# A change to a kernel

A Trainium2 kernel in raw Bass. Each change is traced through the code before it is run; then its result is given, and at the end why.

## The inputs

From the reference program:

~~~python
kernel_name = 'mk_gnn_ffn_d1_gnn_r8_ca4a8a'
~~~

The reference program's inputs, by name, type and shape:

~~~text
x: float32 [6250, 256]
src: int32 [106250]
dst: int32 [106250]
L0_gnn_W1: float32 [256, 256]
L0_gnn_a_src1: float32 [4, 64]
L0_gnn_a_dst1: float32 [4, 64]
L0_gnn_b1: float32 [256]
L0_gnn_W2: float32 [256, 256]
L0_gnn_a_src2: float32 [1, 256]
L0_gnn_a_dst2: float32 [1, 256]
L0_gnn_b2: float32 [256]
L0_ffn_Wr: float32 [256, 8]
L0_ffn_br: float32 [8]
L0_ffn_W1: float32 [8, 256, 256]
L0_ffn_b1: float32 [8, 256]
L0_ffn_g1: float32 [8, 256]
L0_ffn_be1: float32 [8, 256]
L0_ffn_m1: float32 [8, 256]
L0_ffn_v1: float32 [8, 256]
L0_ffn_W2: float32 [8, 256, 256]
L0_ffn_b2: float32 [8, 256]
L0_ffn_g2: float32 [8, 256]
L0_ffn_be2: float32 [8, 256]
L0_ffn_m2: float32 [8, 256]
L0_ffn_v2: float32 [8, 256]
L0_ffn_Wo: float32 [8, 256, 256]
L0_ffn_bo: float32 [8, 256]
~~~

## The kernel

This version passes the check below. Parts that the changes do not touch are left out, as marked.

~~~python
from contextlib import ExitStack
import numpy as np
import concourse.bass as bass
from concourse import mybir
F32 = mybir.dt.float32
F32R = mybir.dt.float32r
BF16 = mybir.dt.bfloat16
I32 = mybir.dt.int32
ALU = mybir.AluOpType
ACT = mybir.ActivationFunctionType
AX = mybir.AxisListType
P = 128
LN_EPS = 1e-5
BN_EPS = 1e-3
SLOPE = 0.2
BATCH = 8
UNIT = 4
BODY = 80
RING = 40
RING2 = 20
PARTS = 3
GT = 4
SUM_TILES = 16
def build_program(nc, x, src, dst, gnn, ffn, out):
    N, F = x.shape
    E = src.shape[0]
    NT = -(-N // P)
    LAST = N - (NT - 1) * P
    ET = -(-E // P)
    EG = -(-ET // P)
    STEPS = -(-(ET + NT - 1) // BODY) * BODY
    ITERS = STEPS // BODY
    NB = BODY // BATCH
    RB = RING // BATCH
    KC = F // P
    HEADS = [gnn[0]["a_src"].shape[0], gnn[1]["a_src"].shape[0]]
    HMAX = max(HEADS)
    ROW = F + 2 * HMAX
    X = ffn["Wr"].shape[1]
    TB = 7
    assert NT % TB == 0 and N == (NT - 1) * P + LAST and KC == 2
    SC = STEPS // 2
    SG = -(-STEPS // P)
    rows_dram = [nc.dram_tensor(f"node_rows_{l}", [NT * P, F + 2 * H], F32, kind="Internal").ap()
                 for l, H in enumerate(HEADS)]
    place_dram = nc.dram_tensor("edge_places", [STEPS, P], BF16, kind="Internal").ap()
    with ExitStack() as whole:
        def sb(name, shape, dt=F32):
            return whole.enter_context(nc.sbuf_tensor(name, shape, dt))
        ps = whole.enter_context(nc.psum_tensor("ps", [P, 8, 512], F32))
        ident = sb("ident", [P, P])
        lane = sb("lane", [P, P])
# ... lines 53 to 55 left out
        edge_place = sb("edge_place", [P, STEPS])
# ... lines 57 to 62 left out
        with ExitStack() as first:
            acc = first.enter_context(nc.sbuf_tensor("acc", [P, NT, ROW], F32))
            w_aug = first.enter_context(nc.sbuf_tensor("w_aug", [P, 2, KC, F + 2 * HMAX], F32))
# ... lines 66 to 70 left out
def prepare(nc, g):
    P_, E, ET, EG, STEPS, SC, SG, NT, F, KC, HMAX, HEADS = (
        P, g["E"], g["ET"], g["EG"], g["STEPS"], g["SC"], g["SG"], g["NT"], g["F"], g["KC"], g["HMAX"], g["HEADS"])
    ps, ident, acc, bias_rows = g["ps"], g["ident"], g["acc"], g["bias_rows"]
    lane, part_iota, w_aug = g["lane"], g["part_iota"], g["w_aug"]
    TABLE = 2 * STEPS // BATCH
# ... lines 77 to 80 left out
    with ExitStack() as ctx:
        def sb(name, shape, dt=F32):
            return ctx.enter_context(nc.sbuf_tensor(name, shape, dt))
        def sem(name):
            return ctx.enter_context(nc.semaphore(name))
# ... lines 86 to 95 left out
        before = sb("before", [P, EG])
# ... lines 97 to 107 left out
        places = sb("places", [P, SG, P], BF16)
# ... lines 109 to 124 left out
        def _(sp):
# ... lines 126 to 145 left out
            sp.dma_start(g["place_dram"][0:(SG - 1) * P, :].rearrange("(g q) p -> q g p", q=P),
                         places[:, 0:SG - 1, :]).then_inc(s_places, 16)
            sp.dma_start(g["place_dram"][(SG - 1) * P:STEPS, :], places[0:rest, SG - 1, :]).then_inc(s_places, 16)
            sp.wait_ge(s_places, 32)
        @block.gpsimd
# ... lines 151 to 169 left out
        def _(dve):
            done = [0]
            def then(ins):
                done[0] += 1
                ins.then_inc(s_v, 1)
                dve.wait_ge(s_v, done[0])
            then(nc.vector.memset(acc[:, :, :], 1.0))
# ... lines 177 to 220 left out
                nc.vector.scalar_tensor_tensor(g["edge_place"][:, cols], step_iota[:, cols], -float(P),
                                               ps[:, 2 + c, 0:SC], ALU.mult, ALU.add)
# ... lines 223 to 271 left out
def transform(nc, g, layer):
    N, F, NT, LAST, KC, ROW, TB, HMAX = (g[k] for k in ("N", "F", "NT", "LAST", "KC", "ROW", "TB", "HMAX"))
    H = g["HEADS"][layer]
    C = F // H
    ps, ident, acc, bias_rows, w_aug, scores = (g[k] for k in ("ps", "ident", "acc", "bias_rows", "w_aug", "scores"))
    x, rows_dram = g["x"], g["rows_dram"][layer]
    with ExitStack() as ctx:
        def sb(name, shape, dt=F32):
            return ctx.enter_context(nc.sbuf_tensor(f"{name}{layer}", shape, dt))
        def sem(name):
            return ctx.enter_context(nc.semaphore(f"{name}{layer}"))
# ... lines 283 to 310 left out
        R = NT // TB
        tail_rows = LAST
        @block.sync
        def _(sp):
            if layer == 0:
                def load(i, last=False):
                    for j in range(TB):
                        sp.wait_ge(s_xn, i * TB + j + 1)
                        if last and j == TB - 1:
                            sp.dma_start(inp[0:tail_rows, j, :], x[(NT - 1) * P:N, :]).then_inc(s_in[j], 16)
                        else:
                            sp.dma_start(inp[:, j, :], x[bass.ds((i * TB + j) * P, P), :]).then_inc(s_in[j], 16)
                with sp.Fori(0, R - 1) as i:
                    load(i)
                load(R - 1, last=True)
        @block.gpsimd
        def _(pool):
            def store(i):
                pool.wait_ge(s_row, (i + 1) * TB)
                pool.wait_ge(s_sco, (i + 1) * TB)
                nc.gpsimd.tensor_copy(acc[:, bass.ds(i * TB, TB), F + H:F + 2 * H],
                                      scores[:, bass.ds(i * TB, TB), 0:H]).then_inc(s_asco, 1)
                pool.wait_ge(s_asco, i + 1)
                pool.dma_start(rows_dram.rearrange("(n p) c -> p n c", p=P)[:, bass.ds(i * TB, TB), :],
                               acc[:, bass.ds(i * TB, TB), 0:F + 2 * H]).then_inc(s_store, 16)
            with pool.Fori(0, R) as i:
                if layer == 1:
# ... lines 338 to 359 left out
        def _(dve):
# ... lines 361 to 366 left out
            def tile_products(i, j):
                n = i * TB + j
                dve.wait_ge(s_tr, n + 1)
                nc.vector.tensor_copy(xT[:, j % 2, :, :],
                                      ps[:, j % 2, 0:KC * P].rearrange("p (k q) -> p k q", k=KC)).then_inc(s_xT, 1)
                dve.wait_ge(s_mm, n + 1)
                nc.vector.tensor_copy(scores[:, bass.ds(n, 1), 0:2 * H],
                                      ps[:, 4 + j % 2, 0:2 * H].unsqueeze(1)).then_inc(s_sco, 1)
            def body(i, last=False):
                if layer == 0:
                    for j in range(TB):
                        dve.wait_ge(s_in[j], i * 16 + 16)
                        dve.sem_inc(s_turn, 1)
                        nc.vector.bn_stats(stats[:, j, :], inp[:, j, :]).then_inc(s_c, 1)
                    for j in range(TB):
                        dve.wait_ge(s_c, i * (TB + 1) + j + 1)
                        dve.sem_inc(s_turn, 1)
                        ins = nc.vector.bn_aggr(mv[:, j, :], stats[:, j, :])
                    ins.then_inc(s_var, 1)
                    dve.wait_ge(s_std, i + 1)
                    nc.vector.reciprocal(rstd[:, :, :], rstd[:, :, :]).then_inc(s_c, 1)
                    dve.wait_ge(s_c, (i + 1) * (TB + 1))
                    for j in range(TB):
                        nc.vector.tensor_scalar(xn[:, j, :], inp[:, j, :], mv[:, j, 0:1], rstd[:, j, :],
                                                ALU.subtract, ALU.mult).then_inc(s_xn, 1)
                else:
                    H0 = g["HEADS"][0]
                    C0 = F // H0
                    sums = acc[:, bass.ds(i * TB, TB), 0:F + H0].rearrange("p n (h c) -> p n h c", h=H0)
                    nc.vector.reciprocal(zinv[:, :, 0:H0], sums[:, :, :, C0]).then_inc(s_c, 1)
                    dve.wait_ge(s_c, i * 3 + 1)
                    for j in range(TB):
                        one = acc[:, bass.ds(i * TB + j, 1), 0:F + H0].rearrange("p a (h c) -> p (a h) c", h=H0)
                        ins = nc.vector.tensor_tensor(
                            inp[:, j, :].rearrange("p (h c) -> p h c", h=H0), one[:, :, 0:C0],
                            zinv[:, j, 0:H0].unsqueeze(2).to_broadcast([P, H0, C0]), ALU.mult)
                    ins.then_inc(s_c, 1)
                    dve.wait_ge(s_pool, i + 1)
                    nc.vector.tensor_scalar(neg[:, :, :], pos[:, :, :], 0.0, None, ALU.min).then_inc(s_c, 1)
                    dve.wait_ge(s_act, i + 1)
                    nc.vector.tensor_scalar(pos[:, :, :], pos[:, :, :], 0.0, -1.0, ALU.max, ALU.add
                                            ).then_inc(s_std, 1)
                    dve.wait_ge(s_std, i + 1)
                    nc.vector.tensor_copy(acc[:, bass.ds(i * TB, TB), F:F + 1],
                                          ones_col[:, :].unsqueeze(1).to_broadcast([P, TB, 1]))
                    for j in range(TB):
                        nc.vector.tensor_tensor(xn[:, j, :], neg[:, j, :], pos[:, j, :], ALU.add).then_inc(s_xn, 1)
                for j in range(TB):
                    tile_products(i, j)
# ... lines 416 to 424 left out
            def transposes(i, j):
                pe.wait_ge(s_xn, TB + i * TB + j + 1)
                for k in range(KC):
                    mm = nc.tensor.transpose(ps[:, j % 2, k * P:(k + 1) * P], xn[:, j, k * P:(k + 1) * P], ident[:, :])
                mm.then_inc(s_tr, 1)
            def product(i, j):
                pe.wait_ge(s_xT, i * TB + j + 1)
                for k in range(KC):
                    nc.tensor.matmul(ps[:, 2 + j % 2, 0:F], xT[:, j % 2, k, :],
                                     w_aug[:, layer, k, 0:F], start=k == 0, stop=k == KC - 1)
                for k in range(KC):
                    mm = nc.tensor.matmul(ps[:, 4 + j % 2, 0:2 * H], xT[:, j % 2, k, :],
                                          w_aug[:, layer, k, F:F + 2 * H], start=k == 0, stop=k == KC - 1)
                mm.then_inc(s_mm, 1)
# ... lines 439 to 444 left out
def guards(nc, g, layer, sb, sem):
    NT, HMAX = g["NT"], g["HMAX"]
    H = g["HEADS"][layer]
    M = 2 * H
# ... lines 449 to 460 left out
    def on_gpsimd(pool):
        pool.wait_ge(s_top_p, 1)
        nc.gpsimd.partition_all_reduce(top[:, :], top_p[:, :], P, bass.bass_isa.ReduceOp.max).then_inc(s_top, 1)
    def on_scalar(act):
        act.wait_ge(s_self, 1)
        nc.scalar.activation(self_w[:, :, :], self_e[:, :, :], ACT.Exp).then_inc(s_selfw, 1)
    def on_vector(dve):
        done = [0]
        def then(ins):
            done[0] += 1
            ins.then_inc(s_c, 1)
            dve.wait_ge(s_c, done[0])
        nc.vector.tensor_reduce(top_p[:, :], scores[:, :, 0:H].rearrange("p n h -> p h n"), AX.X, ALU.max
# ... lines 474 to 485 left out
        parts = table[:, :, :].rearrange("p n (m q) -> p n m q", q=PARTS)
# ... lines 487 to 493 left out
def edge_parts(nc, g, layer, sb, sem, table, s_table, sums, ring_slots, node_of):
    F, NT, ITERS = g["F"], g["NT"], g["ITERS"]
    H = g["HEADS"][layer]
    W = F + H
    ROW = F + 2 * H
    M = 2 * H
    NB = BODY // BATCH
    RU = ring_slots // UNIT
    NU = BODY // UNIT
    BU = BATCH // UNIT
    GROUP = BODY // 2
    GB = GROUP // BATCH
    assert NU % RU == 0
    ps = g["ps"]
    edge_src, edge_place, step_node, step_bank = g["edge_src"], g["edge_place"], g["step_node"], g["step_bank"]
    batch_nodes = g["batch_nodes"][node_of]
    rows_dram = g["rows_dram"][layer]
    LASTB = ITERS * NB - 1
    ring = sb("gathered_rows", [P, ring_slots, ROW])
    idx = sb("gather_index", [P, 2, GROUP], I32)
    onehot_t = sb("onehot_t", [P, 2, BATCH * P], BF16)
    onehot = sb("onehot", [P, 2, BATCH, P])
    place_now = sb("place_now", [P, 2, BATCH])
# ... lines 517 to 520 left out
    weight = sb("weight", [P, 2, BATCH, H])
# ... lines 522 to 530 left out
    s_adm = sem("adm_summed")
# ... lines 532 to 534 left out
    s_oh = sem("onehot_ready")
    s_wt = sem("weighted")
# ... lines 537 to 539 left out
    s_zero = sem("zeros_set")
    def slots_of(unit):
        return ring[:, unit % RU * UNIT:(unit % RU + 1) * UNIT, :]
    class Parts:
        sums_added = s_add
        @staticmethod
        def sync_batch(sp, i, jb):
            b = i * NB + jb
            sp.wait_ge(s_rows_free, b + 1)
            sp.sem_inc(s_sp_turn, 1)
            rows = g["place_dram"][bass.ds(b * BATCH, BATCH), :].rearrange("s p -> (s p)")
            sp.dma_start(onehot_t[:, jb % 2, :], rows.partition_broadcast(P)).then_inc(s_prow[jb % 2], 16)
        @staticmethod
        def gpsimd_batch(pool, i, jb):
# ... lines 554 to 556 left out
            for j in range(BATCH):
                step = jb * BATCH + j
                if j % UNIT == 0:
                    pool.wait_ge(s_prod, i * NU + step // UNIT + 1)
                    pool.sem_inc(s_turn, 1)
                nc.gpsimd.indirect_dma_start(
                    ring[:, step % ring_slots, :], None, rows_dram,
                    bass.IndirectOffsetOnAxis(idx[:, step // GROUP % 2, step % GROUP:step % GROUP + 1], 0)
                ).then_inc(s_gath[step // UNIT % RU], 16)
        @staticmethod
        def scalar_start(act):
            nc.scalar.activation(idx[:, 0, :], edge_src[:, 0:GROUP], ACT.Copy).then_inc(s_idx, 1)
        @staticmethod
        def scalar_batch(act, i, jb):
            nj = (jb + 1) % NB
            b1 = i * NB + jb + 1
            if H == 1:
                nc.scalar.activation(place_now[:, nj % 2, :], edge_place[:, bass.ds(b1 * BATCH, BATCH)], ACT.Copy)
            act.wait_ge(s_scores, b1 + 1)
            nc.scalar.activation(weight[:, nj % 2, :, :], e_less[:, nj % 2, :, :], ACT.Exp).then_inc(s_w, 1)
        @staticmethod
        def scalar_index(act, i, jb, last):
            if jb % GB == 0 and not (last and jb + GB == NB):
                half = jb // GB + 1
                group = i * (NB // GB) + half
                act.wait_ge(s_prod, (group - 1) * (GROUP // UNIT) + RU)
                nc.scalar.activation(idx[:, half % 2, :], edge_src[:, bass.ds(group * GROUP, GROUP)],
                                     ACT.Copy).then_inc(s_idx, 1)
        @staticmethod
        def scalar_first(act):
            if H == 1:
                nc.scalar.activation(place_now[:, 0, :], edge_place[:, 0:BATCH], ACT.Copy)
            act.wait_ge(s_scores, 1)
            nc.scalar.activation(weight[:, 0, :, :], e_less[:, 0, :, :], ACT.Exp).then_inc(s_w, 1)
        @staticmethod
        def vector_start(dve):
            nc.vector.memset(zero_w[:, :], 0.0).then_inc(s_zero, 1)
            nc.vector.memset(zero_r[:, :], 0.0).then_inc(s_zero, 1)
            dve.sem_inc(s_rows_free, 2)
        @staticmethod
        def prepare_piece(dve, i, jb, piece):
            b = i * NB + jb
            h = jb % 2
            if piece == 0:
                dve.wait_ge(s_prow[h], (i * (NB // 2) + jb // 2 + 1) * 16)
                nc.vector.tensor_scalar(onehot_t[:, h, :], onehot_t[:, h, :], g["part_iota"][:, 0:1], None,
                                        ALU.is_equal).then_inc(s_oht, 1)
            if piece == 2 and H > 1:
                places = edge_place[:, bass.ds(b * BATCH, BATCH)]
                nc.vector.tensor_tensor(onehot[:, h, :, :],
                                        g["lane"][:, :].unsqueeze(1).to_broadcast([P, BATCH, P]),
                                        places.unsqueeze(2).to_broadcast([P, BATCH, P]), ALU.is_equal
                                        ).then_inc(s_oh, 1)
            if piece == 4:
                dve.wait_ge(s_admp, b + 1)
                dve.sem_inc(s_rows_free, 1)
                nc.vector.tensor_reduce(
                    adm[:, h, :, :],
                    ps[:, 4, 0:BATCH * M * PARTS].rearrange("p (s m q) -> p s m q", s=BATCH, q=PARTS),
                    AX.X, ALU.add).then_inc(s_adm, 1)
                dve.wait_ge(s_adm, b + 1)
                for u in range(BU):
                    unit = jb * BU + u
                    dve.wait_ge(s_gath[unit % RU], (i * (NU // RU) + unit // RU + 1) * 16 * UNIT)
                    ins = nc.vector.tensor_tensor(
                        e_sum[:, h, u * UNIT:(u + 1) * UNIT, :], slots_of(unit)[:, :, F + H:F + 2 * H],
                        adm[:, h, u * UNIT:(u + 1) * UNIT, 0:H], ALU.add)
                ins.then_inc(s_e, 1)
            if piece == 5:
                dve.wait_ge(s_e, 2 * b + 1)
                nc.vector.scalar_tensor_tensor(e_leaky[:, h, :, :], e_sum[:, h, :, :], SLOPE, e_sum[:, h, :, :],
                                               ALU.mult, ALU.max).then_inc(s_e, 1)
            if piece == 6:
                dve.wait_ge(s_e, 2 * b + 2)
                nc.vector.tensor_tensor(e_less[:, h, :, :], e_leaky[:, h, :, :], adm[:, h, :, H:M], ALU.subtract
                                        ).then_inc(s_scores, 1)
            if piece == 7:
                dve.wait_ge(s_w, b + 1)
                if H == 1:
                    for j in range(BATCH):
                        ins = nc.vector.tensor_scalar(onehot[:, h, j, :], g["lane"][:, :],
                                                      place_now[:, h, j:j + 1], weight[:, h, j, :],
                                                      ALU.is_equal, ALU.mult)
                    ins.then_inc(s_wt, 1)
                else:
                    first = jb * BATCH % ring_slots
                    w_rows = ring[:, first:first + BATCH, 0:W].rearrange("p s (h c) -> p s h c", h=H)
                    nc.vector.tensor_tensor(w_rows, w_rows, weight[:, h, :, :].unsqueeze(3).to_broadcast(
                        [P, BATCH, H, W // H]), ALU.mult).then_inc(s_wt, 1)
        @staticmethod
        def add_batch(dve, i, jb, which, state):
            b = i * NB + jb
            if which == 0:
                _, state["nodes"] = nc.values_load_multi_w_load_instructions(
                    batch_nodes[:, bass.ds(b * 2, 2)], engines=[dve.engine], min_val=0,
                    max_val=sums.shape[1] - 1,
                    skip_runtime_bounds_check_because="prepare() keeps it to the node tiles")
                dve.wait_ge(s_prod, (b + 1) * BU + RU)
            if not (isinstance(i, int) and b == 0 and which == 0):
                dve.wait_ge(s_add, 2 * b + which)
            tile = sums[:, bass.ds(state["nodes"][which], 1), 0:W].rearrange("p a c -> p (a c)")
            nc.vector.tensor_tensor(tile, ps[:, 2 * (jb % 2) + which, 0:W], tile, ALU.add).then_inc(s_add, 1)
        @staticmethod
        def vector_first(dve):
            for piece in range(8):
                Parts.prepare_piece(dve, 0, 0, piece)
        @staticmethod
        def vector_piece(dve, i, j, last, state):
            jb, piece = j // BATCH, j % BATCH
            if piece in (2, 3) and not (isinstance(i, int) and i == 0 and jb == 0):
                Parts.add_batch(dve, i if jb else i - 1, (jb - 1) % NB, piece - 2, state)
            if not (last and jb == NB - 1):
                Parts.prepare_piece(dve, i if jb + 1 < NB else i + 1, (jb + 1) % NB, piece)
        @staticmethod
        def vector_last(dve, state):
            for which in (0, 1):
                Parts.add_batch(dve, ITERS - 1, NB - 1, which, state)
        @staticmethod
        def tensor_start(pe):
            pe.sem_inc(s_prod, RU)
            pe.wait_ge(s_table, 1)
            pe.wait_ge(s_zero, 2)
        @staticmethod
        def node_products(pe, i, jb):
            b = i * NB + jb
            _, nodes = nc.values_load_multi_w_load_instructions(
                step_node[0:1, bass.ds(b * BATCH, BATCH)], engines=[pe.engine], min_val=0, max_val=NT - 1,
                skip_runtime_bounds_check_because="prepare() keeps it to the node tiles")
            pe.wait_ge(s_oht, b + 1)
            for j in range(BATCH):
                mm = nc.tensor.matmul(ps[:, 4, j * M * PARTS:(j + 1) * M * PARTS],
                                      onehot_t[:, jb % 2, j * P:(j + 1) * P],
                                      table[:, bass.ds(nodes[j], 1), 0:M * PARTS].rearrange("p a c -> p (a c)"),
                                      start=True, stop=True)
            mm.then_inc(s_admp, 1)
        @staticmethod
        def tensor_step(pe, i, j, last, state):
            jb, q = j // BATCH, j % BATCH
            b = i * NB + jb
            first_bank = 2 * (jb % 2)
            if q == 0:
                _, state["banks"] = nc.values_load_multi_w_load_instructions(
                    step_bank[0:1, bass.ds(b * BATCH, BATCH)], engines=[pe.engine], min_val=0, max_val=1,
                    skip_runtime_bounds_check_because="a comparison's outcome")
                if not isinstance(i, int) or b >= 2:
                    pe.wait_ge(s_add, 2 * b - 2)
                nc.tensor.matmul(ps[:, first_bank + 1, 0:W], zero_w[:, :], zero_r[:, 0:W], start=True, stop=False,
                                 skip_group_check=True)
                if H > 1:
                    pe.wait_ge(s_oh, b + 1)
                pe.wait_ge(s_wt, b + 1)
            bank = ps[:, first_bank, 0:W] if q == 0 else \
                ps[:, bass.ds(state["banks"][q] + first_bank, 1), 0:W].rearrange("p a c -> p (a c)")
            mm = nc.tensor.matmul(bank, onehot[:, jb % 2, q, :], ring[:, (jb * BATCH + q) % ring_slots, 0:W],
                                  start=q == 0, stop=q == BATCH - 1, skip_group_check=True)
            if q % UNIT == UNIT - 1:
                mm.then_inc(s_prod, 1)
            if q == 1 and not (last and jb == NB - 1):
                Parts.node_products(pe, i if jb + 1 < NB else i + 1, (jb + 1) % NB)
    return Parts
def first_edges(nc, g):
    F, NT, ITERS, HEADS = g["F"], g["NT"], g["ITERS"], g["HEADS"]
    H = HEADS[0]
    W = F + H
    acc = g["acc"]
    NB = BODY // BATCH
    with ExitStack() as ctx:
        def sb(name, shape, dt=F32):
            return ctx.enter_context(nc.sbuf_tensor(f"{name}0", shape, dt))
        def sem(name):
            return ctx.enter_context(nc.semaphore(f"{name}0"))
        table, self_w, s_table, guard_pool, guard_act, guard_dve = guards(nc, g, 0, sb, sem)
        parts = edge_parts(nc, g, 0, sb, sem, table, s_table, acc, RING, "all")
        s_loops = sem("loops_weighted")
        block = ctx.enter_context(nc.Block())
        def loop(eng, body):
            body(0, False)
            with eng.Fori(1, ITERS - 1) as i:
                body(i, False)
            body(ITERS - 1, True)
        @block.sync
        def _(sp):
            def body(i, last):
                for jb in range(NB):
                    parts.sync_batch(sp, i, jb)
            loop(sp, body)
        @block.gpsimd
        def _(pool):
            guard_pool(pool)
            def body(i, last):
                for jb in range(NB):
                    parts.gpsimd_batch(pool, i, jb)
            loop(pool, body)
        @block.scalar
        def _(act):
            parts.scalar_start(act)
            guard_act(act)
            parts.scalar_first(act)
            def body(i, last):
                for jb in range(NB):
                    if not (last and jb == NB - 1):
                        parts.scalar_batch(act, i, jb)
                    parts.scalar_index(act, i, jb, last)
            loop(act, body)
        @block.vector
        def _(dve):
# ... lines 763 to 766 left out
            nc.vector.tensor_tensor(loops, loops, self_w[:, :, :].unsqueeze(3).to_broadcast(
                [P, NT, H, W // H]), ALU.mult).then_inc(s_loops, 1)
            parts.vector_first(dve)
            dve.wait_ge(s_loops, 1)
            def body(i, last):
                for j in range(BODY):
                    parts.vector_piece(dve, i, j, last, state)
# ... lines 774 to 776 left out
        def _(pe):
            state = {}
            parts.tensor_start(pe)
            parts.node_products(pe, 0, 0)
            def body(i, last):
                for j in range(BODY):
                    parts.tensor_step(pe, i, j, last, state)
            loop(pe, body)
def edges_and_mixture(nc, g):
    N, F, NT, LAST, KC, X, ITERS = (g[k] for k in ("N", "F", "NT", "LAST", "KC", "X", "ITERS"))
# ... lines 787 to 789 left out
    W = F + 1
    NB = BODY // BATCH
    TOK = GT * P
    GROUPS = (NT - 1) // GT
    assert NT - 1 == GROUPS * GT and GROUPS + 1 >= ITERS
    PRE_STEPS = 24
    PRE = 6
    with ExitStack() as ctx:
        def sb(name, shape, dt=F32):
            return ctx.enter_context(nc.sbuf_tensor(f"m_{name}", shape, dt))
        def sem(name):
            return ctx.enter_context(nc.semaphore(f"m_{name}"))
# ... lines 802 to 829 left out
        def xr_half(half, tiles):
            return xr[:, bass.ds(half, 1), 0:tiles, :].rearrange("p a n f -> p (a n) f")
        assert TOK == KC * F
        table, self_w, s_table, guard_pool, guard_act, guard_dve = guards(nc, g, 1, sb, sem)
        parts = edge_parts(nc, g, 1, sb, sem, table, s_table, sums, RING2, "ring")
# ... lines 835 to 852 left out
        CH = 2 * KC * X
        NSM = 2 * 5 * KC * X + 3 + KC - 1
        NW = 3 * X
        def products_of(tiles):
            yield "hidden", 0, 0, 0, 7
            yield "hidden", 0, 0, 1, 5
            for e in range(X):
                yield "hidden", 1, e, 0, 5
                yield "hidden", 1, e, 1, 6
                if e + 1 < X:
                    yield "hidden", 0, e + 1, 0, 7
                    yield "hidden", 0, e + 1, 1, 5
                yield "output", 2, e, 0, 6
                if tiles > 2:
                    yield "output", 2, e, 1, 7
        slots = list(products_of(GT))
        SLOTS = len(slots)
        hidden = [(m, e, c) for kind, m, e, c, _ in slots if kind == "hidden"]
        rank = {k: n for n, k in enumerate(hidden)}
        def step_of(k):
            if k < 0:
                return PRE_STEPS * (k + PRE) // PRE
            return PRE_STEPS + (BODY - PRE_STEPS) * k // SLOTS
        def outputs_before(grp, tiles, e, c):
            return grp * 2 * X + e * (2 if tiles > 2 else 1) + c
        def slots_of_group(tiles):
            return len(list(products_of(tiles)))
        def schedule(eng, edge, ffn_part):
            def iteration(i, edges, group, tiles, last=False):
                for k in range(-PRE, SLOTS if tiles != 1 else slots_of_group(1)):
                    ffn_part(i, group, tiles, k)
                    if edges:
                        for j in range(step_of(k), step_of(k + 1)):
                            edge(i, j, last)
# ... lines 887 to 908 left out
            def edge(i, j, last):
                jb = j // BATCH + 2
                if j % BATCH == 0 and not (last and jb >= NB):
                    parts.sync_batch(sp, i + jb // NB, jb % NB)
            def load_group(grp, tiles):
                if tiles == 1:
                    sp.dma_start(xr[0:LAST, GROUPS % 2, 0, :], x[(NT - 1) * P:N, :]).then_inc(s_x, 16)
                    sp.dma_start(own[:, 0:1, :], rows_dram[(NT - 1) * P:NT * P, :].rearrange(
                        "(n p) c -> p n c", p=P)).then_inc(s_own, 16)
                else:
                    sp.dma_start(xr_half(grp % 2, GT), x[bass.ds(grp * TOK, TOK), :].rearrange(
                        "(n p) f -> p n f", p=P)).then_inc(s_x, 16)
                    sp.dma_start(own[:, :, :], rows_dram[bass.ds(grp * TOK, TOK), :].rearrange(
                        "(n p) c -> p n c", p=P)).then_inc(s_own, 16)
# ... lines 923 to 959 left out
        def _(pool):
            guard_pool(pool)
            def body(i):
                for jb in range(NB):
                    parts.gpsimd_batch(pool, i, jb)
            with pool.Fori(0, ITERS) as i:
                body(i)
        @block.scalar
        def _(act):
# ... lines 969 to 973 left out
            parts.scalar_first(act)
            def edge(i, j, last):
                jb, q = j // BATCH, j % BATCH
                if q == 6 and not (last and jb == NB - 1):
                    parts.scalar_batch(act, i, jb)
                if q == 7:
                    parts.scalar_index(act, i, jb, last)
            def part(i, grp, tiles, k):
# ... lines 982 to 990 left out
                T = tiles * P
# ... lines 992 to 1028 left out
        def _(dve):
            done = [0]
            state = {}
            def then(ins):
                done[0] += 1
                ins.then_inc(s_bnc, 1)
                dve.wait_ge(s_bnc, done[0])
            nc.vector.memset(eps[:, 0:1], LN_EPS).then_inc(s_eps, 1)
# ... lines 1037 to 1051 left out
            def edge(i, j, last):
                parts.vector_piece(dve, i, j, last, state)
                if last and j == BODY - 1:
                    parts.vector_last(dve, state)
            def part(i, grp, tiles, k):
# ... lines 1057 to 1067 left out
                T = tiles * P
                half = grp % 2
                mine = xr_half(half, tiles)
                def my_tile(q):
                    return xr[:, bass.ds(half, 1), q, :].rearrange("p a f -> p (a f)")
# ... lines 1073 to 1080 left out
                if k == -PRE + 1:
# ... lines 1082 to 1092 left out
                    for q in range(tiles):
                        ins = nc.vector.scalar_tensor_tensor(my_tile(q), own[:, q, 0:F], zinv[:, q, :], my_tile(q),
                                                             ALU.mult, ALU.add)
                    ins.then_inc(s_c, 1)
                    dve.wait_ge(s_c, grp * 6 + 4)
                    dve.sem_inc(s_turn, 1)
                    for q in range(tiles):
                        ins = nc.vector.bn_stats(stats[:, q, :], my_tile(q))
                    ins.then_inc(s_c, 1)
                    dve.wait_ge(s_c, grp * 6 + 5)
                    dve.sem_inc(s_turn, 1)
                    for q in range(tiles):
                        ins = nc.vector.bn_aggr(mv[:, q, :], stats[:, q, :])
                    ins.then_inc(s_st, 1)
                if k == -PRE + 2:
                    if tiles == GT:
# ... lines 1109 to 1112 left out
                    for q in range(tiles):
                        nc.vector.tensor_scalar(xn[:, q, 0:F], my_tile(q), mv[:, q, 0:1], rstd[:, q, :],
                                                ALU.subtract, ALU.mult).then_inc(s_xn, 1)
                if k == -PRE + 3:
                    for c in range(KC):
                        dve.wait_ge(s_xhi, grp * KC + c + 1)
                        nc.vector.tensor_tensor(x_lo[:, c, 0:T], h_f[:, c, 0:T], x_hi[:, c, 0:T].bitcast(F32),
                                                ALU.subtract).then_inc(s_xlo, 1)
                    dve.wait_ge(s_log, grp + 1)
                    nc.vector.tensor_tensor(logit[:, 0:tiles, :], ps[:, 7, 0:tiles * X].rearrange("p (n e) -> p n e", e=X),
                                            br[:, :].unsqueeze(1).to_broadcast([P, tiles, X]), ALU.add
                                            ).then_inc(s_r, 1)
                    dve.wait_ge(s_r, grp * 4 + 1)
                    nc.vector.tensor_reduce(lmax[:, 0:tiles, :], logit[:, 0:tiles, :], AX.X, ALU.max).then_inc(s_r, 1)
                    dve.wait_ge(s_r, grp * 4 + 2)
                    nc.vector.tensor_tensor(logit[:, 0:tiles, :], logit[:, 0:tiles, :],
                                            lmax[:, 0:tiles, :].to_broadcast([P, tiles, X]), ALU.subtract
                                            ).then_inc(s_lm, 1)
                if k == -PRE + 4:
                    dve.wait_ge(s_ex, grp + 1)
                    nc.vector.tensor_reduce(lsum[:, 0:tiles, :], prob[:, 0:tiles, :], AX.X, ALU.add).then_inc(s_r, 1)
                    dve.wait_ge(s_r, grp * 4 + 3)
                    nc.vector.reciprocal(lsum[:, 0:tiles, :], lsum[:, 0:tiles, :]).then_inc(s_r, 1)
                    dve.wait_ge(s_r, grp * 4 + 4)
                    nc.vector.tensor_tensor(prob[:, 0:tiles, :], prob[:, 0:tiles, :],
                                            lsum[:, 0:tiles, :].to_broadcast([P, tiles, X]), ALU.mult
                                            ).then_inc(s_pr, 1)
                if k == -PRE + 5:
                    dve.wait_ge(s_pt, grp + 1)
                    nc.vector.tensor_copy(probT[:, 0:tiles, :], ps[0:X, 5, 0:T].rearrange("e (n p) -> e n p", p=P)
                                          ).then_inc(s_ptc, 1)
                    for q in range(tiles):
                        if q % 2 == 0:
                            dve.wait_ge(s_bop, grp * 2 + q // 2 + 1)
                        nc.vector.tensor_tensor(my_tile(q), ps[:, 7 - q // 2, (q % 2) * F:(q % 2 + 1) * F],
                                                my_tile(q), ALU.add).then_inc(s_yin, 1)
                if k >= 0:
# ... lines 1150 to 1155 left out
                    else:
                        for q in range(2 * c, min(2 * c + 2, tiles)):
# ... lines 1158 to 1164 left out
                            nc.vector.scalar_tensor_tensor(
                                my_tile(q), ps[:, bank, (q % 2) * F:(q % 2 + 1) * F], prob[:, q, e:e + 1],
                                my_tile(q), ALU.mult, ALU.add).then_inc(s_ya, 1)
            schedule(dve, edge, part)
        @block.tensor
        def _(pe):
            state = {}
            parts.tensor_start(pe)
            parts.node_products(pe, 0, 0)
            def edge(i, j, last):
                parts.tensor_step(pe, i, j, last, state)
            def split_product(bank, a_hi, a_lo, b_hi, b_lo):
                pairs = [(a_hi[k], b_hi[k]) for k in range(KC)] + [(a_lo[k], b_hi[k]) for k in range(KC)] + \
                    [(a_hi[k], b_lo[k]) for k in range(KC)]
                for n, (a, b) in enumerate(pairs):
                    mm = nc.tensor.matmul(bank, a, b, start=n == 0, stop=n == len(pairs) - 1)
                return mm
            def part(i, grp, tiles, k):
                if grp is None:
                    return
                T = tiles * P
# ... lines 1186 to 1204 left out
                    for q in range(tiles):
                        mm = nc.tensor.transpose(ps[0:X, 5, q * P:(q + 1) * P], prob[:, q, :], ident[:, :])
                    mm.then_inc(s_pt, 1)
                if k == 0:
                    pe.wait_ge(s_ptc, grp + 1)
                    for q in range(tiles):
                        mm = nc.tensor.matmul(ps[:, 7 - q // 2, (q % 2) * F:(q % 2 + 1) * F], probT[:, q, :],
                                              bo[:, :], start=True, stop=True)
                        if q % 2 or q == tiles - 1:
                            mm.then_inc(s_bop, 1)
                    pe.wait_ge(s_xlo, grp * KC + KC)
                    pe.wait_ge(s_yin, grp * GT + tiles)
                if k < 0:
                    return
                kind, m, e, c, bank = list(products_of(tiles))[k]
                done_before = 1 + grp * GT * X
# ... lines 1221 to 1253 left out
_GNN = ("W", "a_src", "a_dst", "b")
_FFN = ("Wr", "br", "W1", "b1", "g1", "be1", "m1", "v1", "W2", "b2", "g2", "be2", "m2", "v2", "Wo", "bo")
_INS = ["x", "src", "dst"] + [f"L0_gnn_{n}{l}" for l in (1, 2) for n in _GNN] + [f"L0_ffn_{n}" for n in _FFN]
def kernel(**inputs):
# ... lines 1258 to 1263 left out
    for name in _INS:
        a = _np.ascontiguousarray(inputs[name])
        arrays[f"in_{name}_dram"] = a
        aps[name] = nc.dram_tensor(f"in_{name}_dram", a.shape, _mybir.dt.from_np(a.dtype), kind="ExternalInput").ap()
    shape = arrays["in_x_dram"].shape
    out = nc.dram_tensor("out_0_dram", shape, _mybir.dt.float32, kind="ExternalOutput").ap()
# ... lines 1270 to 1275 left out
~~~

## The check

Each version is built for the chip and then run in the instruction-level simulator with its race detector on. The run must end, and the outputs must be finite and agree with the reference within bounds. A version can fail by a data race, a semaphore race, a deadlock, NaN or inf, wrong values, a read of memory that it has not written, or a refusal by the build. The simulator fills memory that was never written with NaN and refuses most reads of bytes that still belong to an earlier tile.

## Change 1, to the kernel above

~~~diff
--- before.py
+++ after.py
@@ -594,20 +594,14 @@
             nc.vector.memset(zero_r[:, :], 0.0).then_inc(s_zero, 1)
             dve.sem_inc(s_rows_free, 2)
         @staticmethod
-        def prepare_piece(dve, i, jb, piece):
+        def scores_of(dve, i, jb, stage):
             b = i * NB + jb
             h = jb % 2
-            if piece == 0:
+            if stage == "node one-hot":
                 dve.wait_ge(s_prow[h], (i * (NB // 2) + jb // 2 + 1) * 16)
                 nc.vector.tensor_scalar(onehot_t[:, h, :], onehot_t[:, h, :], g["part_iota"][:, 0:1], None,
                                         ALU.is_equal).then_inc(s_oht, 1)
-            if piece == 2 and H > 1:
-                places = edge_place[:, bass.ds(b * BATCH, BATCH)]
-                nc.vector.tensor_tensor(onehot[:, h, :, :],
-                                        g["lane"][:, :].unsqueeze(1).to_broadcast([P, BATCH, P]),
-                                        places.unsqueeze(2).to_broadcast([P, BATCH, P]), ALU.is_equal
-                                        ).then_inc(s_oh, 1)
-            if piece == 4:
+            if stage == "sum":
                 dve.wait_ge(s_admp, b + 1)
                 dve.sem_inc(s_rows_free, 1)
                 nc.vector.tensor_reduce(
@@ -622,27 +616,37 @@
                         e_sum[:, h, u * UNIT:(u + 1) * UNIT, :], slots_of(unit)[:, :, F + H:F + 2 * H],
                         adm[:, h, u * UNIT:(u + 1) * UNIT, 0:H], ALU.add)
                 ins.then_inc(s_e, 1)
-            if piece == 5:
+            if stage == "leaky":
                 dve.wait_ge(s_e, 2 * b + 1)
                 nc.vector.scalar_tensor_tensor(e_leaky[:, h, :, :], e_sum[:, h, :, :], SLOPE, e_sum[:, h, :, :],
                                                ALU.mult, ALU.max).then_inc(s_e, 1)
-            if piece == 6:
+            if stage == "less guard":
                 dve.wait_ge(s_e, 2 * b + 2)
                 nc.vector.tensor_tensor(e_less[:, h, :, :], e_leaky[:, h, :, :], adm[:, h, :, H:M], ALU.subtract
                                         ).then_inc(s_scores, 1)
-            if piece == 7:
+        @staticmethod
+        def weigh(dve, i, jb, u):
+            b = i * NB + jb
+            h = jb % 2
+            if u == 0:
+                if H > 1:
+                    places = edge_place[:, bass.ds(b * BATCH, BATCH)]
+                    nc.vector.tensor_tensor(onehot[:, h, :, :],
+                                            g["lane"][:, :].unsqueeze(1).to_broadcast([P, BATCH, P]),
+                                            places.unsqueeze(2).to_broadcast([P, BATCH, P]), ALU.is_equal
+                                            ).then_inc(s_oh, 1)
                 dve.wait_ge(s_w, b + 1)
-                if H == 1:
-                    for j in range(BATCH):
-                        ins = nc.vector.tensor_scalar(onehot[:, h, j, :], g["lane"][:, :],
-                                                      place_now[:, h, j:j + 1], weight[:, h, j, :],
-                                                      ALU.is_equal, ALU.mult)
-                    ins.then_inc(s_wt, 1)
-                else:
-                    first = jb * BATCH % ring_slots
-                    w_rows = ring[:, first:first + BATCH, 0:W].rearrange("p s (h c) -> p s h c", h=H)
-                    nc.vector.tensor_tensor(w_rows, w_rows, weight[:, h, :, :].unsqueeze(3).to_broadcast(
-                        [P, BATCH, H, W // H]), ALU.mult).then_inc(s_wt, 1)
+            if H == 1:
+                for j in range(u * UNIT, (u + 1) * UNIT):
+                    ins = nc.vector.tensor_scalar(onehot[:, h, j, :], g["lane"][:, :],
+                                                  place_now[:, h, j:j + 1], weight[:, h, j, :],
+                                                  ALU.is_equal, ALU.mult)
+            else:
+                w_rows = slots_of(jb * BU + u)[:, :, 0:W].rearrange("p s (h c) -> p s h c", h=H)
+                ins = nc.vector.tensor_tensor(
+                    w_rows, w_rows, weight[:, h, u * UNIT:(u + 1) * UNIT, :].unsqueeze(3).to_broadcast(
+                        [P, UNIT, H, W // H]), ALU.mult)
+            ins.then_inc(s_wt, 1)
         @staticmethod
         def add_batch(dve, i, jb, which, state):
             b = i * NB + jb
@@ -658,15 +662,27 @@
             nc.vector.tensor_tensor(tile, ps[:, 2 * (jb % 2) + which, 0:W], tile, ALU.add).then_inc(s_add, 1)
         @staticmethod
         def vector_first(dve):
-            for piece in range(8):
-                Parts.prepare_piece(dve, 0, 0, piece)
+            for stage in ("node one-hot", "sum", "leaky", "less guard"):
+                Parts.scores_of(dve, 0, 0, stage)
+            for u in range(BU):
+                Parts.weigh(dve, 0, 0, u)
+            Parts.scores_of(dve, 0, 1, "node one-hot")
         @staticmethod
         def vector_piece(dve, i, j, last, state):
             jb, piece = j // BATCH, j % BATCH
             if piece in (2, 3) and not (isinstance(i, int) and i == 0 and jb == 0):
                 Parts.add_batch(dve, i if jb else i - 1, (jb - 1) % NB, piece - 2, state)
+            i1, jb1 = i + (jb + 1) // NB, (jb + 1) % NB
             if not (last and jb == NB - 1):
-                Parts.prepare_piece(dve, i if jb + 1 < NB else i + 1, (jb + 1) % NB, piece)
+                if piece == 0:
+                    Parts.scores_of(dve, i1, jb1, "sum")
+                if piece == 1:
+                    Parts.scores_of(dve, i1, jb1, "leaky")
+                    Parts.scores_of(dve, i1, jb1, "less guard")
+                if piece in (3, 5):
+                    Parts.weigh(dve, i1, jb1, piece // 4)
+            if piece == 6 and not (last and jb >= NB - 2):
+                Parts.scores_of(dve, i + (jb + 2) // NB, (jb + 2) % NB, "node one-hot")
         @staticmethod
         def vector_last(dve, state):
             for which in (0, 1):
@@ -683,6 +699,8 @@
                 step_node[0:1, bass.ds(b * BATCH, BATCH)], engines=[pe.engine], min_val=0, max_val=NT - 1,
                 skip_runtime_bounds_check_because="prepare() keeps it to the node tiles")
             pe.wait_ge(s_oht, b + 1)
+            if not isinstance(i, int) or b >= 1:
+                pe.wait_ge(s_adm, b)
             for j in range(BATCH):
                 mm = nc.tensor.matmul(ps[:, 4, j * M * PARTS:(j + 1) * M * PARTS],
                                       onehot_t[:, jb % 2, j * P:(j + 1) * P],
@@ -704,15 +722,15 @@
                                  skip_group_check=True)
                 if H > 1:
                     pe.wait_ge(s_oh, b + 1)
-                pe.wait_ge(s_wt, b + 1)
+                pe.wait_ge(s_wt, (b + 1) * BU)
             bank = ps[:, first_bank, 0:W] if q == 0 else \
                 ps[:, bass.ds(state["banks"][q] + first_bank, 1), 0:W].rearrange("p a c -> p (a c)")
             mm = nc.tensor.matmul(bank, onehot[:, jb % 2, q, :], ring[:, (jb * BATCH + q) % ring_slots, 0:W],
                                   start=q == 0, stop=q == BATCH - 1, skip_group_check=True)
             if q % UNIT == UNIT - 1:
                 mm.then_inc(s_prod, 1)
-            if q == 1 and not (last and jb == NB - 1):
-                Parts.node_products(pe, i if jb + 1 < NB else i + 1, (jb + 1) % NB)
+            if q == BATCH - 1 and not (last and jb >= NB - 2):
+                Parts.node_products(pe, i + (jb + 2) // NB, (jb + 2) % NB)
     return Parts
 def first_edges(nc, g):
     F, NT, ITERS, HEADS = g["F"], g["NT"], g["ITERS"], g["HEADS"]
@@ -778,6 +796,7 @@
             state = {}
             parts.tensor_start(pe)
             parts.node_products(pe, 0, 0)
+            parts.node_products(pe, 0, 1)
             def body(i, last):
                 for j in range(BODY):
                     parts.tensor_step(pe, i, j, last, state)
@@ -974,7 +993,7 @@
             parts.scalar_first(act)
             def edge(i, j, last):
                 jb, q = j // BATCH, j % BATCH
-                if q == 6 and not (last and jb == NB - 1):
+                if q == 1 and not (last and jb == NB - 1):
                     parts.scalar_batch(act, i, jb)
                 if q == 7:
                     parts.scalar_index(act, i, jb, last)
@@ -1171,6 +1190,7 @@
             state = {}
             parts.tensor_start(pe)
             parts.node_products(pe, 0, 0)
+            parts.node_products(pe, 0, 1)
             def edge(i, j, last):
                 parts.tensor_step(pe, i, j, last, state)
             def split_product(bank, a_hi, a_lo, b_hi, b_lo):
~~~

### Trace

1. Hunks in order.
 - `prepare_piece` becomes `scores_of` (stages by name) and `weigh` (per unit). These touch `onehot_t`, `adm`, `e_sum`, `e_leaky`, `e_less`, `onehot`, the ring, PSUM bank 4, and `s_oht`, `s_adm`, `s_e`, `s_scores`, `s_oh`, `s_wt` (now BU = 2 per batch).
 - `vector_first` also makes batch 1's node one-hot.
 - `vector_piece`: sum at piece 0, leaky and less guard at 1, weigh at 3 and 5, node one-hot of batch b+2 at 6.
 - `node_products` gains a wait on `s_adm`.
 - `tensor_step` waits `(b + 1) * BU` and calls `node_products` for b+2 at q = 7, formerly for b+1 at q = 1.
 - Both tensor programs issue `node_products(pe, 0, 1)` up front.
 - The mixture's scalar edge runs `scalar_batch` at q = 1 instead of q = 6.

2. `weigh` indices. `piece // 4` gives 0 for piece 3 and 1 for piece 5. `slots_of(jb * BU + u)` names ring slots (unit % RU)*4 to +3. For RING2, RU = 5, batch 2 has units 4 and 5, which are slots 16-19 and 0-3. The product reads `(jb * BATCH + q) % ring_slots` = 16..19, 0..3, so they agree. `s_wt` reaches 2(b+1) after both units of batch b, as the product's wait asks.

3. Does `weigh` for batch b+1 overwrite a one-hot that the tensor engine still reads? `onehot[:, (b+1)%2]` was last read by batch b-1. `add_batch` for b-1 at piece 2 waits `s_prod` >= b*BU + RU, which covers all of b-1's products, and `weigh` starts at piece 3. For b = 0 no add runs, and slot 1 is fresh. It closes on that wait.

4. Bank 4 has a single copy while products now run further ahead. `node_products` of batch n waits `s_adm` >= n, so the reduction of n-1 has finished reading bank 4. At the start, batch 1 waits `s_adm` >= 1, raised by `vector_first`'s sum of batch 0. The guard also keeps `s_admp` from running past the reduction. No bank conflict follows.

5. `onehot_t` reuse. Rows of b+2 are loaded after `s_rows_free` >= b+3, raised after `s_admp` >= b+1, so node products of b have read the half. The comparison at piece 6 then waits `s_prow[h]`. With NB = 10 the parity survives the wrap, and for jb = 8 the count for (i+1, 0) is ((i+1)*5 + 1)*16. This closes.

6. Scalar side. `scalar_batch` for b rewrites `place_now` and `weight` of parity (b+1)%2, last read by `weigh` of b-1 at vector piece 5 of batch b-2. The preceding `scalar_batch` waited `s_scores` >= b+1, raised at piece 1 of batch b-1, later on the strictly FIFO VectorE queue (the Trainium skill's PSUM page). At q = 1 it needs `s_scores` of piece 1, and weighing follows at piece 3, so the positions fit.

7. Order of waits in `first_edges`, with no other work between. Vector (b, 0) needs tensor (b-1, 7). Tensor (b, 0) needs vector (b-1, 5). Tensor (b, 7) needs vector (b, 0) and (b, 6). Vector (b, 6) needs only the row load. For ring reuse with RU = 10, the sum of b+1 needs unit 2b+3 gathered, which needs product unit 2b-7, in batch b-4. Each chain points to an earlier position, so there is no cycle here.

8. The mixture interleaves FFN parts. The printed loop is `for k in range(-PRE, ...)`: `ffn_part(i, group, tiles, k)`, then edges `range(step_of(k), step_of(k + 1))`. With PRE = 6 and PRE_STEPS = 24, `step_of(-1)` = 24*5//6 = 20 and `step_of(0)` = 24. Thus every engine's order is part -1, edges 20, 21, 22, 23, part 0. Does an FFN wait point forwards across those edges?

9. Vector part at `k == -PRE + 5`, which is k = -1, holds `dve.wait_ge(s_bop, grp * 2 + q // 2 + 1)`. The printed increment is in the tensor part under `if k == 0`: `mm.then_inc(s_bop, 1)`. So vector part -1 waits for tensor part 0, one position later. For this to end, the tensor engine must finish edges 20 to 23 while the vector engine has not yet begun its own edge 20.

10. Before the change, tensor edges 20 to 23 are jb = 2, q = 4..7. These are plain products whose weights were awaited at q = 0 (j = 16), and `node_products` ran at q = 1 (j = 17), needing the one-hot of vector piece 0 (j = 16). Nothing in 20..23 needed vector edges 20 or later, so the forward wait was harmless.

11. After the change, tensor edge 23 is jb = 2, q = 7 and calls `node_products` for jb = 4, with `pe.wait_ge(s_oht, b + 1)`. With base B = i*10 the wait is for B + 5. Vector increments of `s_oht`: two in `vector_first`, then one at piece 6 of each batch. By edge 19 in iteration i the pieces 6 at j = 6 and j = 14 have run, giving B + 4 (for i = 0: 2 + 2 = 4). The fifth comes at j = 22, after vector part -1. So `s_oht` stays at B + 4.

12. The cycle: vector part -1 waits `s_bop` from tensor part 0; tensor part 0 stands behind tensor edge 23 on the same in-order stream; tensor edge 23 waits `s_oht` from vector edge 22; vector edge 22 stands behind vector part -1. Could another increment break it? `s_oht` is raised only in the "node one-hot" stage, and no other printed `s_bop` increment exists. The `s_adm` wait is met at vector j = 16 and plays no role.

13. Does any iteration have both edges and a group? `part` returns when `grp is None`, so one iteration may be without a group, and the tail of `schedule` is partly left out. The assertion `GROUPS + 1 >= ITERS` and the signature `iteration(i, edges, group, tiles, last)` show groups run beside edge iterations. The skip `last and jb >= NB - 2` does not reach jb = 2, so the first such iteration with a full group meets the cycle.

14. Weighing: data order, counts and bank 4 all close in steps 2 to 7. The one fault found is the circular wait of step 12. It depends on no timing and comes in the mixture phase, before outputs are complete. Its remaining uncertainty is only the unprinted tail of `schedule`. The forecast is a hang.

Verdict before the run: it deadlocks (chance of passing: 5 in 100).

### Result

The version deadlocked.

~~~text
DeadlockException: Deadlock detected!
simulate(): machine quiescent with 7 timeline(s) still parked — deadlock:
  Core 0: DVE waits for PE, PE waits for DVE.
  The program has branches, so an instruction said to be still to come may never run.
  Core 0: DVE is stuck at I-11664 (TensorTensor, kernel.py:1141): m_logits_ready (Sem241) is 0 and must be >= 1. PE I-15775 (Matmult, kernel.py:1219) would add 1, but comes 25 instructions after I-15706, where PE is stuck; 4 more instructions would add to it.
  Core 0: PE is stuck at I-15706 (EventSemaphore, just before kernel.py:705): m_onehot_t_ready (Sem206) is 13 and must be >= 14. DVE I-11577 (TensorScalarPtr, kernel.py:602) adds 1 on each pass of its loop, and DVE is stuck in that loop at I-11664; 17 more instructions would add to it.
  Core 0: SP is stuck at I-9256 (EventSemaphore, just before kernel.py:551): m_place_rows_free (Sem216) is 15 and must be >= 16. DVE I-11430 (EventSemaphore, just before kernel.py:607) adds 1 on each pass of its loop, and DVE is stuck in that loop at I-11664; 18 more instructions would add to it.
  Core 0: ACT is stuck at I-9954 (Activation, kernel.py:1028): m_logits_less_max (Sem242) is 0 and must be >= 1. DVE I-11672 (TensorTensor, kernel.py:1147) would add 1, but comes 4 instructions after I-11664, where DVE is stuck; 4 more instructions would add to it.
  ... the rest is left out
~~~

## Trying a fix

Steps 11 and 12 found this fault; it strikes one batch sooner. PE's 14 for Sem206 is batch 13's, asked at edge 15; DVE made 13 and waits for Sem241 in part -3, before edge 14. The comparison must precede edges 12 and 20, so piece 3, keeping the two-batch lead.

~~~diff
--- before.py
+++ after.py
@@ -682,5 +682,5 @@
                 if piece in (3, 5):
                     Parts.weigh(dve, i1, jb1, piece // 4)
-            if piece == 6 and not (last and jb >= NB - 2):
+            if piece == 3 and not (last and jb >= NB - 2):
                 Parts.scores_of(dve, i + (jb + 2) // NB, (jb + 2) % NB, "node one-hot")
         @staticmethod
~~~

The comparisons now stand at vector edges 3, 11 and 19, before parts -5, -3 and -1, so tensor edges 7, 15 and 23 need nothing behind those parts. Counts and operands stay the same. The row load for the comparison sits at sync edge 0 of the batch, a margin of three edges instead of six; an unprinted wait on SP, or a forward wait in another FFN part, could still close a cycle. Both seem unlikely. Chance of passing: 84 in 100.

The patched version passed the check.

The run confirms that both phases end with agreeing outputs and that no race was found; the patched version was not run on a chip. The increment of `s_log` stands in left-out lines; only the message places it, 25 instructions after the wait where PE is stuck. The patch cures the order. It gives up three edges of slack between a batch's row load and its comparison, in `first_edges` too, where no cycle was found. "The comparison must precede edges 12 and 20" holds only while the FFN waits and `node_products` stay put: issuing `node_products` later, or waiting later for logits and `s_bop`, could also serve.

## Why change 1 failed

The rule comes from the code and the message: a wait must not depend on work behind it in its own stream, through whatever other stream the dependence runs. Before the change, node products ran at q = 1 (edges 9 and 17), so tensor edges 12 to 15 and 20 to 23 needed no later vector edge. The Trainium skill's page on debugging hangs lists unsatisfiable semaphore waits as a cause, so a chip would hang too (not run).

The trace in hindsight. The mechanism was right, but the pair was not the one reported. Steps 8 to 12 decided it: a vector part waiting forward across tensor edges that now call `node_products`. They tested only `s_bop` at part -1 and left the printed `dve.wait_ge(s_log, grp + 1)` at part -3 untested.

Step 13 is false: "the first such iteration with a full group meets the cycle". That iteration stops earlier, at 13 against 14 rather than B + 4 = 14 against B + 5 = 15 (B = 10). The result settles its doubt about the left-out schedule: a group does run beside edges. In step 8, "every engine's order" is too wide: GpSimd loops over `gpsimd_batch` alone, without FFN parts. The cycle does not turn on that.

The `s_bop` cycle stood in the failing version, unreached. The patched version lacks it too: the comparison that tensor edge 23 needs is made at vector edge 19, before part -1.

To carry over. When work that waits on another engine is moved in an interleaved schedule (here two edges earlier, for batch 13 from edge 17 to edge 15), list every wait in the other engine's parts whose increment lies at a later position, and check each edge between them, starting from the earliest part.
